# A change to a kernel

A Trainium2 kernel in raw Bass. Each change is traced through the code before it is run; then its result is given, and at the end why.

## The inputs

From the reference program:

~~~python
kernel_name = 'mk_dlrm_tower_d1_rec_r8_7e53a9'
~~~

The reference program's inputs, by name, type and shape:

~~~text
dense_ctx: float32 [1024, 16]
ids: int32 [1024, 32]
tbl_0: float32 [1250, 16]
tbl_1: float32 [1000, 16]
tbl_2: float32 [1000, 16]
tbl_3: float32 [12500, 16]
tbl_4: float32 [12500, 16]
tbl_5: float32 [1250, 16]
tbl_6: float32 [1000, 16]
tbl_7: float32 [12500, 16]
tbl_8: float32 [12500, 16]
tbl_9: float32 [1250, 16]
tbl_10: float32 [125000, 16]
tbl_11: float32 [1000, 16]
tbl_12: float32 [1250, 16]
tbl_13: float32 [125000, 16]
tbl_14: float32 [1250, 16]
tbl_15: float32 [125000, 16]
tbl_16: float32 [1250, 16]
tbl_17: float32 [125000, 16]
tbl_18: float32 [125000, 16]
tbl_19: float32 [125000, 16]
tbl_20: float32 [1000, 16]
tbl_21: float32 [1000, 16]
tbl_22: float32 [12500, 16]
tbl_23: float32 [1000, 16]
tbl_24: float32 [1250, 16]
tbl_25: float32 [1250, 16]
tbl_26: float32 [1000, 16]
tbl_27: float32 [12500, 16]
tbl_28: float32 [1000, 16]
tbl_29: float32 [1000, 16]
tbl_30: float32 [125000, 16]
tbl_31: float32 [1250, 16]
W_top1: float32 [208, 512]
b_top1: float32 [512]
W_top2: float32 [512, 256]
b_top2: float32 [256]
W_top3: float32 [256, 1]
L0_rec_W0: float32 [32, 32, 64]
L0_rec_W1: float32 [32, 64, 64]
L0_rec_W2: float32 [32, 64, 64]
~~~

## The kernel

This version passes the check below.

~~~python
from contextlib import ExitStack
import numpy as np
import concourse.bass as bass
from concourse import mybir
F32 = mybir.dt.float32
I32 = mybir.dt.int32
ALU = mybir.AluOpType
ACT = mybir.ActivationFunctionType
SUMS = 5
BATCH, FIELDS, DIM, HID = 1024, 32, 16, 64
P128 = 128
QUAD = 32
TILES = BATCH // P128
DPP = 4
PPT = DIM // DPP
PAIRS = TILES * PPT
COLS = DPP * P128
CHUNK = COLS // 2
ROT = P128 // FIELDS
L1_FULL = FIELDS // 2 // ROT
L1_TILES = L1_FULL + 1
WHEEL = FIELDS + FIELDS // 2
DVE_PAIRS = 3
MT = FIELDS // 4
GROUP = 4
GROUPS = 2 * MT // GROUP
TPC = FIELDS // PPT
TOP1, TOP2 = 512, 256
M1, M2 = TOP1 // P128, TOP2 // P128
HALF = BATCH // 2
def build_program(nc, dense_t, ids, tables, w0_fwd, w0_bwd, w1_cin, w2_cin,
                  w_top1, b_top1, w_top2, b_top2, w_top3, y_out):
    ctx = ExitStack()
    with ctx:
        def sb(name, shape, dt=F32):
            return ctx.enter_context(nc.sbuf_tensor(name, shape, dt))
        def pb(name, shape):
            return ctx.enter_context(nc.psum_tensor(name, shape, F32))
        def sem(name):
            return ctx.enter_context(nc.semaphore(name))
        ids_sb = sb("ids_sb", [P128, FIELDS], I32)
        rows = sb("rows", [P128, FIELDS, DIM])
        rows4 = sb("rows4", [P128, DIM, 4, FIELDS])
        ident = sb("ident", [P128, P128])
        x4 = sb("x4", [P128, 2, COLS])
        rot = sb("rot", [P128, 2, L1_TILES, COLS])
        z1 = sb("z1", [P128, 2, L1_TILES, COLS])
        xb = sb("xb", [P128, PPT, MT, COLS])
        z = sb("z", [P128, 2, 2, GROUP, COLS])
        r12 = sb("r12", [P128, PPT, COLS])
        r3 = sb("r3", [HID, PPT, COLS])
        r = [r12[0:HID, :, :], r12[HID:P128, :, :], r3[:, :, :]]
        zacc = [sb("zacc12", [P128, COLS]), sb("zacc3", [HID, COLS])]
        zsum = [sb("zsum12", [P128, BATCH]), sb("zsum3d", [HID + DIM, BATCH])]
        w0_sb = sb("w0_sb", [P128, L1_TILES, HID])
        w0b_sb = sb("w0b_sb", [P128, L1_FULL, HID])
        w1_sb = sb("w1_sb", [P128, 2 * MT, HID])
        w2_sb = sb("w2_sb", [P128, 2 * MT, HID])
        wt1_sb = sb("wt1_sb", [P128, 2, TOP1])
        wt2_sb = sb("wt2_sb", [P128, M1, TOP2])
        wt3_sb = sb("wt3_sb", [P128, M2])
        bt1_sb = sb("bt1_sb", [P128, M1])
        bt2_sb = sb("bt2_sb", [P128, M2])
        h1 = xb[:, 0, :, :].rearrange("p (h m) n -> p h m n", h=2)
        h2 = xb[:, 1, 0:2 * M2, :].rearrange("p (h m) n -> p h m n", h=2)
        y_sb = xb[0:1, 2, 0:2, :].rearrange("p h n -> p (h n)")
        wheel = nc.dram_tensor("wheel", (PPT, WHEEL, COLS), F32, kind="Internal").ap()
        xk = [pb(f"xk{n}", [P128, 2, COLS]) for n in (2, 3)]
        acc1 = pb("acc_l1", [P128, COLS])
        acc = [pb(f"acc_l23_{n}", [P128, COLS]) for n in range(2)]
        turned = pb("turned", [P128, COLS])
        h1_ps = [xk[0][:, 0, :], xk[0][:, 1, :], xk[1][:, 0, :], xk[1][:, 1, :]]
        h2_ps = [acc[0][:, :], acc[1][:, :]]
        y_ps = [turned[0:1, :], acc1[QUAD:QUAD + 1, :]]
        ids_loaded = [sem(f"ids_loaded{c}") for c in range(PPT)]
        gathered = [sem(f"gathered{c}") for c in range(PPT)]
        gather_let_go = sem("gather_let_go")
        ident_zero, ident_ready = sem("ident_zero"), sem("ident_ready")
        cin_w_loaded = [sem("w0_loaded"), sem("w1_loaded"), sem("w2_loaded")]
        w0_ready = sem("w0_ready")
        tower_loaded = sem("tower_loaded")
        rows_spread = sem("rows_spread")
        pair_turned = sem("pair_turned")
        x4_ready = sem("x4_ready")
        wheel_stored = [sem(f"wheel_stored{s}") for s in range(2)]
        rot_loaded = [sem(f"rot_loaded{s}") for s in range(2)]
        xb_loaded = [sem(f"xb_loaded{s}") for s in range(PPT)]
        z1_ready = sem("z1_ready")
        l1_done = sem("l1_done")
        z_ready = [sem("z2_ready"), sem("z3_ready")]
        z_used = [sem("z2_used"), sem("z3_used")]
        r_ready = [sem(f"r{n}_ready") for n in (1, 2, 3)]
        xk_ready = [sem("xk2_ready"), sem("xk3_ready")]
        summed = [sem("summed12"), sem("summed3")]
        h1_done, h1_ready = sem("h1_done"), sem("h1_ready")
        h2_done, h2_ready = sem("h2_done"), sem("h2_ready")
        y_done, y_ready, y_stored = sem("y_done"), sem("y_ready"), sem("y_stored")
        def wait(eng, s, value):
            if not isinstance(value, int) or value > 0:
                eng.wait_ge(s, value)
        def in_range(t):
            return not isinstance(t, int) or 0 <= t < PAIRS
        def alone(p):
            return in_range(p - 3) != in_range(p - 5)
        def steps(eng, step, last, first=0, peeled=2):
            for tile in range(first, peeled):
                for j in range(PPT):
                    step(tile, j)
            with eng.Fori(peeled, last + 1) as tile:
                for j in range(PPT):
                    step(tile, j)
            for tile in range(last + 1, TILES + 2):
                for j in range(PPT):
                    step(tile, j)
        block = ctx.enter_context(nc.Block())
        @block.sync
        def _(sp):
            def load_ids(tile, c):
                sp.dma_start(ids_sb[:, TPC * c:TPC * (c + 1)],
                             ids[bass.ts(tile, P128), TPC * c:TPC * (c + 1)]).then_inc(ids_loaded[c], 16)
            for c in range(PPT):
                load_ids(0, c)
            sp.dma_start(w0_sb[:, 0:L1_FULL, :], w0_fwd[:, 0:L1_FULL, :]).then_inc(cin_w_loaded[0], 16)
            sp.dma_start(w0_sb[0:FIELDS, L1_FULL, :], w0_fwd[0:FIELDS, L1_FULL, :]).then_inc(cin_w_loaded[0], 16)
            sp.dma_start(w0b_sb[:, :, :], w0_bwd).then_inc(cin_w_loaded[0], 16)
            sp.dma_start(w1_sb[:, :, :], w1_cin).then_inc(cin_w_loaded[1], 16)
            sp.dma_start(w2_sb[:, :, :], w2_cin).then_inc(cin_w_loaded[2], 16)
            for dst, src in ((wt1_sb[:, 0, :], w_top1[0:P128, :]), (wt1_sb[0:HID + DIM, 1, :], w_top1[P128:, :]),
                             (wt2_sb[:, :, :], w_top2), (wt3_sb[:, :], w_top3), (bt1_sb[:, :], b_top1),
                             (bt2_sb[:, :], b_top2), (zsum[1][HID:HID + DIM, :], dense_t)):
                sp.dma_start(dst, src).then_inc(tower_loaded, 16)
            def spread_fields(t, jj):
                wait(sp, z_ready[1], GROUPS * (t - 4) + GROUPS)
                for q in range(4):
                    src = wheel[jj, q:, :]
                    src = bass.AP(src.tensor, src.offset, [[0, QUAD], [4 * COLS, MT], [1, COLS]])
                    sp.dma_start(xb[QUAD * q:QUAD * (q + 1), jj, :, :], src).then_inc(xb_loaded[jj], 16)
            def step(tile, j):
                t = PPT * tile + j
                slot = j % 2
                if in_range(t - 2) and not (isinstance(t, int) and t < PPT + 2):
                    spread_fields(t - 2, (j - 2) % PPT)
                if in_range(t):
                    sp.wait_ge(x4_ready, t + 1)
                    sp.dma_start(wheel[j], x4[0:WHEEL, slot, :]).then_inc(wheel_stored[slot], 16)
                    sp.wait_ge(wheel_stored[slot], 16 * (2 * tile + j // 2 + 1))
                    for g in range(ROT):
                        tiles = L1_TILES if g == 0 else L1_FULL
                        src = wheel[j, g:, :]
                        src = bass.AP(src.tensor, src.offset, [[COLS, FIELDS], [ROT * COLS, tiles], [1, COLS]])
                        sp.dma_start(rot[FIELDS * g:FIELDS * (g + 1), slot, 0:tiles, :], src)\
                            .then_inc(rot_loaded[slot], 16)
                if isinstance(t, int) and 1 <= t <= PPT:
                    spread_fields(t - 1, (j - 1) % PPT)
                c = (j + 2) % PPT
                nxt = tile + (1 if j < 2 else 2)
                if not isinstance(nxt, int) or nxt < TILES:
                    sp.wait_ge(gathered[c], 16 * TPC * nxt)
                    load_ids(nxt, c)
            for c in range(2):
                sp.wait_ge(gathered[c], 16 * TPC)
                load_ids(1, c)
            steps(sp, step, TILES - 3)
            sp.wait_ge(y_ready, 2)
            sp.dma_start(y_out, y_sb).then_inc(y_stored, 16)
            sp.wait_ge(y_stored, 16)
        @block.gpsimd
        def _(pool):
            def gather(tile, c):
                pool.wait_ge(ids_loaded[c], 16 * (tile + 1))
                wait(pool, rows_spread, PPT * tile)
                pool.sem_inc(gather_let_go, 1)
                for n in range(TPC * c, TPC * (c + 1)):
                    pool.indirect_dma_start(
                        out=rows[:, n, :], out_offset=None, in_=tables[n],
                        in_offset=bass.IndirectOffsetOnAxis(ap=ids_sb[:, n:n + 1], axis=0),
                    ).then_inc(gathered[c], 16)
            def dim_sum(n, tile, jj):
                if jj == 0:
                    return
                t = PPT * tile + jj
                out, zs = (r12, zsum[0]) if n == 0 else (r3, zsum[1][0:HID, :])
                pool.wait_ge(r_ready[n + 1], t + 1)
                wait(pool, summed[n], SUMS * tile + jj - 1)
                first = out[:, 0, :] if jj == 1 else zacc[n][:, :]
                pool.tensor_tensor(zacc[n][:, :], first, out[:, jj, :], ALU.add).then_inc(summed[n], 1)
                if jj == PPT - 1:
                    pool.wait_ge(summed[n], SUMS * tile + 3)
                    pool.tensor_tensor(zacc[n][:, 0:CHUNK], zacc[n][:, 0:CHUNK], zacc[n][:, CHUNK:COLS], ALU.add)\
                        .then_inc(summed[n], 1)
                    pool.wait_ge(summed[n], SUMS * tile + 4)
                    pool.tensor_tensor(zs[:, bass.ts(tile, P128)], zacc[n][:, 0:P128], zacc[n][:, P128:CHUNK], ALU.add)\
                        .then_inc(summed[n], 1)
            pool.memset(ident[:, :], 0.0).then_inc(ident_zero, 1)
            pool.wait_ge(ident_zero, 1)
            pool.affine_select(out=ident[:, :], in_=ident[:, :], compare_op=ALU.not_equal, fill=1.0, base=0,
                               pattern=[[-1, P128]], channel_multiplier=1).then_inc(ident_ready, 1)
            for c in range(PPT):
                gather(0, c)
            def step(tile, j):
                t = PPT * tile + j - 1
                if in_range(t) and not (isinstance(t, int) and t < DVE_PAIRS):
                    slot = (j - 1) % 2
                    if isinstance(t, int) and t == DVE_PAIRS:
                        pool.wait_ge(z1_ready, 2 * DVE_PAIRS)
                    pool.wait_ge(rot_loaded[slot], 16 * ROT * (2 * tile + (j - 1) // 2 + 1))
                    pool.wait_ge(x4_ready, t + 1)
                    wait(pool, l1_done, t - 1)
                    pool.tensor_tensor(z1[:, slot, 0:L1_FULL, :],
                                       x4[:, slot, :].unsqueeze(1).broadcast_to([P128, L1_FULL, COLS]),
                                       rot[:, slot, 0:L1_FULL, :], ALU.mult).then_inc(z1_ready, 1)
                    pool.tensor_tensor(z1[0:FIELDS, slot, L1_FULL, :], x4[0:FIELDS, slot, :],
                                       rot[0:FIELDS, slot, L1_FULL, :], ALU.mult).then_inc(z1_ready, 1)
                if not isinstance(tile, int) or tile + 1 < TILES:
                    gather(tile + 1, j)
                for n in range(2):
                    lag = 4 + 2 * n
                    i, jj = tile + (j - lag) // PPT, (j - lag) % PPT
                    if not isinstance(i, int) or 0 <= i < TILES:
                        dim_sum(n, i, jj)
            steps(pool, step, TILES - 2)
        @block.scalar
        def _(act):
            def spread_rows(tile):
                for c in range(PPT):
                    act.wait_ge(gathered[c], 16 * TPC * (tile + 1))
                wait(act, pair_turned, PPT * tile)
                for jj in range(PPT):
                    dims = slice(DPP * jj, DPP * (jj + 1))
                    src = rows[:, :, dims].rearrange("p m d -> p d m").unsqueeze(2).broadcast_to([P128, DPP, 4, FIELDS])
                    nc.scalar.activation(rows4[:, dims, :, :], src, ACT.Copy).then_inc(rows_spread, 1)
            def relu(n, tile, jj, done, done_at, sums, halves):
                act.wait_ge(done, done_at)
                wait(act, summed[n // 2], SUMS * (tile - 1) + max(jj, 1))
                if halves:
                    for c in range(2):
                        last = nc.scalar.activation(r[n][:, jj, CHUNK * c:CHUNK * (c + 1)],
                                                    sums[HID * c:HID * (c + 1), 0:CHUNK], ACT.Relu)
                else:
                    side = HID * (n - 1)
                    last = nc.scalar.activation(r[n][:, jj, :], sums[side:side + HID, :], ACT.Relu)
                last.then_inc(r_ready[n], 1)
            def spread(n, t, jj, u):
                act.wait_ge(r_ready[n], t + 1)
                wait(act, z_ready[n], GROUPS * (t - 1) + GROUPS // 2 * (u + 1))
                if u == 0:
                    for q in (0, 2):
                        last = nc.scalar.activation(xk[n][QUAD * q:QUAD * (q + 2), 0, :], r[n][:, jj, :], ACT.Copy)
                else:
                    for q in range(4):
                        k0 = QUAD * ((q + 1) % 2)
                        last = nc.scalar.activation(xk[n][QUAD * q:QUAD * (q + 1), 1, :], r[n][k0:k0 + QUAD, jj, :],
                                                    ACT.Copy)
                last.then_inc(xk_ready[n], 1)
            def to_sbuf(p, tile, j):
                slot = j % 2
                act.wait_ge(pair_turned, p + 1)
                wait(act, z1_ready, 2 * (p - 2) + 2)
                wait(act, xb_loaded[j], 16 * 4 * tile)
                nc.scalar.activation(x4[:, slot, :], turned[:, :], ACT.Copy).then_inc(x4_ready, 1)
            nc.scalar.preload_act_table(ACT.Relu)
            spread_rows(0)
            def step(tile, j):
                p = PPT * tile + j
                t1, t2 = p - 2, p - 4
                if in_range(t1):
                    relu(0, tile + (j - 2) // PPT, (j - 2) % PPT, l1_done, t1 + 1, acc1, True)
                    if isinstance(t1, int) and t1 == 2:
                        spread_rows(1)
                    spread(0, t1, (j - 2) % PPT, 0)
                if in_range(t2):
                    spread(1, t2, j, 0)
                if in_range(p):
                    to_sbuf(p, tile, j)
                if in_range(t1):
                    spread(0, t1, (j - 2) % PPT, 1)
                if in_range(t2):
                    spread(1, t2, j, 1)
                if j == PPT - 1 and (not isinstance(tile, int) or tile + 1 < TILES):
                    spread_rows(tile + 1)
                t = p - 3
                if in_range(t):
                    relu(1, tile + (j - 3) // PPT, (j - 3) % PPT, z_used[0], GROUPS * (t + 1), acc[j % 2], alone(p))
                t = p - 5
                if in_range(t):
                    relu(2, tile + (j - 5) // PPT, (j - 5) % PPT, z_used[1], GROUPS * (t + 1), acc[j % 2], alone(p))
            for p in range(3):
                to_sbuf(p, 0, p)
            relu(0, 0, 0, l1_done, 1, acc1, True)
            spread(0, 0, 0, 0)
            spread(0, 0, 0, 1)
            to_sbuf(3, 0, 3)
            relu(0, 0, 1, l1_done, 2, acc1, True)
            spread(0, 1, 1, 0)
            spread(0, 1, 1, 1)
            relu(1, 0, 0, z_used[0], GROUPS, acc[1], True)
            steps(act, step, TILES - 2, first=1, peeled=3)
            act.wait_ge(tower_loaded, 16 * 7)
            for half in range(2):
                for m in range(M1):
                    act.wait_ge(h1_done, M1 * half + m + 1)
                    nc.scalar.activation(h1[:, half, m, :], h1_ps[m], ACT.Relu, bias=bt1_sb[:, m:m + 1])\
                        .then_inc(h1_ready, 1)
            for half in range(2):
                for m in range(M2):
                    act.wait_ge(h2_done, M2 * half + m + 1)
                    nc.scalar.activation(h2[:, half, m, :], h2_ps[m], ACT.Relu, bias=bt2_sb[:, m:m + 1])\
                        .then_inc(h2_ready, 1)
            for half in range(2):
                act.wait_ge(y_done, half + 1)
                nc.scalar.activation(y_sb[:, HALF * half:HALF * (half + 1)], y_ps[half], ACT.Copy).then_inc(y_ready, 1)
        @block.vector
        def _(dve):
            dve.wait_ge(cin_w_loaded[0], 48)
            for lo, hi, a in ((QUAD, 2 * QUAD, 0), (2 * QUAD, P128, 0), (0, P128, 1)):
                b = L1_FULL if a else 1
                nc.vector.tensor_tensor(w0_sb[lo:hi, a:b, :], w0_sb[lo:hi, a:b, :], w0b_sb[lo:hi, a:b, :],
                                        ALU.add).then_inc(w0_ready, 1)
            def products(n, t, s, tile_s, g):
                u, v0 = g // 2, GROUP * (g % 2)
                if g == 0:
                    dve.wait_ge(xb_loaded[s], 16 * 4 * (tile_s + 1))
                if g % 2 == 0:
                    dve.wait_ge(xk_ready[n], 2 * t + u + 1)
                wait(dve, z_used[n], GROUPS * t + g - 1)
                nc.vector.tensor_tensor(z[:, n, g % 2, :, :], xb[:, s, v0:v0 + GROUP, :],
                                        xk[n][:, u, :].unsqueeze(1).broadcast_to([P128, GROUP, COLS]),
                                        ALU.mult).then_inc(z_ready[n], 1)
            def first_products(t, slot):
                dve.wait_ge(rot_loaded[slot], 16 * ROT * (t // 2 + 1))
                dve.wait_ge(x4_ready, t + 1)
                wait(dve, l1_done, t - 1)
                nc.vector.tensor_tensor(z1[:, slot, 0:L1_FULL, :],
                                        x4[:, slot, :].unsqueeze(1).broadcast_to([P128, L1_FULL, COLS]),
                                        rot[:, slot, 0:L1_FULL, :], ALU.mult).then_inc(z1_ready, 1)
                nc.vector.tensor_tensor(z1[0:FIELDS, slot, L1_FULL, :], x4[0:FIELDS, slot, :],
                                        rot[0:FIELDS, slot, L1_FULL, :], ALU.mult).then_inc(z1_ready, 1)
            def step(tile, j):
                for g in range(GROUPS):
                    for n, lag in ((0, 3), (1, 5)):
                        t = PPT * tile + j - lag
                        if in_range(t):
                            products(n, t, (j - lag) % PPT, tile + (j - lag) // PPT, g)
            first_products(0, 0)
            first_products(1, 1)
            for g in range(GROUPS):
                products(0, 0, 0, 0, g)
            first_products(2, 0)
            steps(dve, step, TILES - 1, first=1)
        @block.tensor
        def _(pe):
            pe.wait_ge(ident_ready, 1)
            def layer1(t, slot, tiles=range(L1_TILES)):
                if tiles[0] == 0:
                    pe.wait_ge(z1_ready, 2 * t + 2)
                    wait(pe, r_ready[0], t)
                for k in tiles:
                    rows_k = P128 if k < L1_FULL else FIELDS
                    for c in range(2):
                        last = nc.tensor.matmul(acc1[HID * c:HID * (c + 1), 0:CHUNK], w0_sb[0:rows_k, k, :],
                                                z1[0:rows_k, slot, k, CHUNK * c:CHUNK * (c + 1)],
                                                start=k == 0, stop=k == L1_TILES - 1)
                if tiles[-1] == L1_TILES - 1:
                    last.then_inc(l1_done, 1)
            weights = (w1_sb, w2_sb)
            def both_layers(p, bank, g):
                pe.wait_ge(z_ready[0], GROUPS * (p - 3) + g + 1)
                pe.wait_ge(z_ready[1], GROUPS * (p - 5) + g + 1)
                for v in range(GROUP):
                    k = GROUP * g + v
                    for n in range(2):
                        last = nc.tensor.matmul(acc[bank][HID * n:HID * (n + 1), :], weights[n][:, k, :],
                                                z[:, n, g % 2, v, :], start=k == 0, stop=k == 2 * MT - 1)
                        if v == GROUP - 1:
                            last.then_inc(z_used[n], 1)
            def one_layer(n, t, bank, g):
                pe.wait_ge(z_ready[n], GROUPS * t + g + 1)
                for v in range(GROUP):
                    k = GROUP * g + v
                    for c in range(2):
                        last = nc.tensor.matmul(acc[bank][HID * c:HID * (c + 1), 0:CHUNK], weights[n][:, k, :],
                                                z[:, n, g % 2, v, CHUNK * c:CHUNK * (c + 1)],
                                                start=k == 0, stop=k == 2 * MT - 1)
                last.then_inc(z_used[n], 1)
            def turn(p, j):
                pe.wait_ge(rows_spread, p + 1)
                wait(pe, x4_ready, p)
                for d in range(DPP):
                    last = nc.tensor.transpose(turned[:, P128 * d:P128 * (d + 1)],
                                               rows4[:, DPP * j + d, :, :].rearrange("p g m -> p (g m)"), ident[:, :])
                last.then_inc(pair_turned, 1)
            def step(tile, j):
                p = PPT * tile + j
                if in_range(p - 3) or in_range(p - 5):
                    wait(pe, r_ready[1], min(p - 4, PAIRS) if isinstance(p, int) else p - 4)
                    wait(pe, r_ready[2], p - 6)
                for g in range(GROUPS):
                    if g < GROUPS - 1 and in_range(p - 2):
                        layer1(p - 2, j % 2, range(2 * g, min(2 * g + 2, L1_TILES)))
                    if g == GROUPS - 1 and in_range(p):
                        turn(p, j)
                    if in_range(p - 3) and in_range(p - 5):
                        both_layers(p, j % 2, g)
                    elif in_range(p - 3):
                        one_layer(0, p - 3, j % 2, g)
                    elif in_range(p - 5):
                        one_layer(1, p - 5, j % 2, g)
            for p in range(3):
                turn(p, p)
            pe.wait_ge(w0_ready, 3)
            layer1(0, 0)
            turn(3, 3)
            layer1(1, 1)
            pe.wait_ge(cin_w_loaded[1], 16)
            pe.wait_ge(cin_w_loaded[2], 16)
            for g in range(GROUPS):
                one_layer(0, 0, 1, g)
            steps(pe, step, TILES - 1, first=1)
            pe.wait_ge(tower_loaded, 16 * 7)
            for half in range(2):
                cols = slice(HALF * half, HALF * (half + 1))
                for n in range(2):
                    pe.wait_ge(summed[n], SUMS * (TILES // 2) * (half + 1))
                for m in range(M1):
                    if half == 0:
                        pe.wait_ge(z_ready[m // 2], GROUPS * PAIRS)
                    else:
                        pe.wait_ge(h1_ready, m + 1)
                    ms = slice(P128 * m, P128 * (m + 1))
                    nc.tensor.matmul(h1_ps[m], wt1_sb[:, 0, ms], zsum[0][:, cols], start=True, stop=False)
                    nc.tensor.matmul(h1_ps[m], wt1_sb[0:HID + DIM, 1, ms], zsum[1][:, cols], start=False, stop=True)\
                        .then_inc(h1_done, 1)
            for half in range(2):
                for m in range(M2):
                    if half == 0:
                        pe.wait_ge(r_ready[2], PAIRS)
                    else:
                        pe.wait_ge(h2_ready, m + 1)
                    for k in range(M1):
                        pe.wait_ge(h1_ready, M1 * half + k + 1)
                        last = nc.tensor.matmul(h2_ps[m], wt2_sb[:, k, P128 * m:P128 * (m + 1)], h1[:, half, k, :],
                                                start=k == 0, stop=k == M1 - 1)
                    last.then_inc(h2_done, 1)
            pe.wait_ge(x4_ready, PAIRS)
            for k in range(M2):
                for half in range(2):
                    pe.wait_ge(h2_ready, M2 * half + k + 1)
                    last = nc.tensor.matmul(y_ps[half], wt3_sb[:, k:k + 1], h2[:, half, k, :], start=k == 0, stop=k == M2 - 1)
                    if k == M2 - 1:
                        last.then_inc(y_done, 1)
def rotated(w):
    m = np.arange(FIELDS)[None, :, None]
    s = np.arange(ROT)[:, None, None] + ROT * np.arange(L1_TILES)[None, None, :]
    other = (m + s) % FIELDS
    fwd = w[m, other].reshape(P128, L1_TILES, HID)
    bwd = w[other, m].reshape(P128, L1_TILES, HID)[:, :L1_FULL]
    return np.ascontiguousarray(fwd), np.ascontiguousarray(bwd)
def interleaved(w):
    q = np.arange(4)[:, None, None, None]
    hh = np.arange(QUAD)[None, :, None, None]
    u = np.arange(2)[None, None, :, None]
    v = np.arange(MT)[None, None, None, :]
    out = w[4 * v + q, QUAD * ((q + u) % 2) + hh]
    return np.ascontiguousarray(out.reshape(P128, 2 * MT, HID))
def kernel(**inputs):
    import concourse.bacc as bacc
    from concourse.bass_utils import run_bass_kernel_spmd
    a = {k: np.asarray(v) for k, v in inputs.items()}
    w0_fwd, w0_bwd = rotated(a["L0_rec_W0"])
    arrays = {
        "dense_t": np.ascontiguousarray(a["dense_ctx"].T),
        "ids": a["ids"],
        "w0_fwd": w0_fwd, "w0_bwd": w0_bwd,
        "w1_cin": interleaved(a["L0_rec_W1"]), "w2_cin": interleaved(a["L0_rec_W2"]),
        "w_top1": a["W_top1"],
        "b_top1": np.ascontiguousarray(a["b_top1"].reshape(M1, P128).T),
        "w_top2": np.ascontiguousarray(a["W_top2"].reshape(M1, P128, TOP2).transpose(1, 0, 2)),
        "b_top2": np.ascontiguousarray(a["b_top2"].reshape(M2, P128).T),
        "w_top3": np.ascontiguousarray(a["W_top3"].reshape(M2, P128).T),
    }
    for n in range(FIELDS):
        arrays[f"tbl_{n}"] = a[f"tbl_{n}"]
    nc = bacc.Bacc("TRN2", target_bir_lowering=False, num_devices=1)
    aps = {k: nc.dram_tensor(k, v.shape, mybir.dt.from_np(v.dtype), kind="ExternalInput").ap()
           for k, v in arrays.items()}
    y = nc.dram_tensor("y", (1, BATCH), F32, kind="ExternalOutput").ap()
    build_program(nc, aps["dense_t"], aps["ids"], [aps[f"tbl_{n}"] for n in range(FIELDS)],
                  aps["w0_fwd"], aps["w0_bwd"], aps["w1_cin"], aps["w2_cin"], aps["w_top1"],
                  aps["b_top1"], aps["w_top2"], aps["b_top2"], aps["w_top3"], y)
    result = run_bass_kernel_spmd(nc, [arrays], core_ids=[0])
    return result.results[0]["y"].reshape(BATCH, 1)
~~~

## The check

Each version is built for the chip and then run in the instruction-level simulator with its race detector on. The run must end, and the outputs must be finite and agree with the reference within bounds. A version can fail by a data race, a semaphore race, a deadlock, NaN or inf, wrong values, a read of memory that it has not written, or a refusal by the build. The simulator fills memory that was never written with NaN and refuses most reads of bytes that still belong to an earlier tile.

## Change 1, to the kernel above

~~~diff
--- before.py
+++ after.py
@@ -69,6 +69,7 @@
         acc1 = pb("acc_l1", [P128, COLS])
         acc = [pb(f"acc_l23_{n}", [P128, COLS]) for n in range(2)]
         turned = pb("turned", [P128, COLS])
+        rot0_ps = [xk[0][:, 0, :], xk[0][:, 1, :], xk[1][:, 0, :], xk[1][:, 1, :], acc[0][0:FIELDS, :]]
         h1_ps = [xk[0][:, 0, :], xk[0][:, 1, :], xk[1][:, 0, :], xk[1][:, 1, :]]
         h2_ps = [acc[0][:, :], acc[1][:, :]]
         y_ps = [turned[0:1, :], acc1[QUAD:QUAD + 1, :]]
@@ -81,6 +82,7 @@
         tower_loaded = sem("tower_loaded")
         rows_spread = sem("rows_spread")
         pair_turned = sem("pair_turned")
+        first_rot_turned = sem("first_rot_turned")
         x4_ready = sem("x4_ready")
         wheel_stored = [sem(f"wheel_stored{s}") for s in range(2)]
         rot_loaded = [sem(f"rot_loaded{s}") for s in range(2)]
@@ -144,14 +146,14 @@
                     sp.wait_ge(x4_ready, t + 1)
                     sp.dma_start(wheel[j], x4[0:WHEEL, slot, :]).then_inc(wheel_stored[slot], 16)
                     sp.wait_ge(wheel_stored[slot], 16 * (2 * tile + j // 2 + 1))
-                    for g in range(ROT):
+                    for g in range(ROT if not isinstance(t, int) or t > 0 else 0):
                         tiles = L1_TILES if g == 0 else L1_FULL
                         src = wheel[j, g:, :]
                         src = bass.AP(src.tensor, src.offset, [[COLS, FIELDS], [ROT * COLS, tiles], [1, COLS]])
                         sp.dma_start(rot[FIELDS * g:FIELDS * (g + 1), slot, 0:tiles, :], src)\
                             .then_inc(rot_loaded[slot], 16)
-                if isinstance(t, int) and 1 <= t <= PPT:
-                    spread_fields(t - 1, (j - 1) % PPT)
+                if isinstance(t, int) and t < PPT:
+                    spread_fields(t, j)
                 c = (j + 2) % PPT
                 nxt = tile + (1 if j < 2 else 2)
                 if not isinstance(nxt, int) or nxt < TILES:
@@ -203,7 +205,7 @@
                     slot = (j - 1) % 2
                     if isinstance(t, int) and t == DVE_PAIRS:
                         pool.wait_ge(z1_ready, 2 * DVE_PAIRS)
-                    pool.wait_ge(rot_loaded[slot], 16 * ROT * (2 * tile + (j - 1) // 2 + 1))
+                    pool.wait_ge(rot_loaded[slot], 16 * ROT * (2 * tile + (j - 1) // 2 + slot))
                     pool.wait_ge(x4_ready, t + 1)
                     wait(pool, l1_done, t - 1)
                     pool.tensor_tensor(z1[:, slot, 0:L1_FULL, :],
@@ -221,11 +223,12 @@
             steps(pool, step, TILES - 2)
         @block.scalar
         def _(act):
-            def spread_rows(tile):
-                for c in range(PPT):
-                    act.wait_ge(gathered[c], 16 * TPC * (tile + 1))
-                wait(act, pair_turned, PPT * tile)
-                for jj in range(PPT):
+            def spread_rows(tile, pairs=range(PPT)):
+                if pairs[0] == 0:
+                    for c in range(PPT):
+                        act.wait_ge(gathered[c], 16 * TPC * (tile + 1))
+                    wait(act, pair_turned, PPT * tile)
+                for jj in pairs:
                     dims = slice(DPP * jj, DPP * (jj + 1))
                     src = rows[:, :, dims].rearrange("p m d -> p d m").unsqueeze(2).broadcast_to([P128, DPP, 4, FIELDS])
                     nc.scalar.activation(rows4[:, dims, :, :], src, ACT.Copy).then_inc(rows_spread, 1)
@@ -259,7 +262,6 @@
                 wait(act, xb_loaded[j], 16 * 4 * tile)
                 nc.scalar.activation(x4[:, slot, :], turned[:, :], ACT.Copy).then_inc(x4_ready, 1)
             nc.scalar.preload_act_table(ACT.Relu)
-            spread_rows(0)
             def step(tile, j):
                 p = PPT * tile + j
                 t1, t2 = p - 2, p - 4
@@ -284,8 +286,12 @@
                 t = p - 5
                 if in_range(t):
                     relu(2, tile + (j - 5) // PPT, (j - 5) % PPT, z_used[1], GROUPS * (t + 1), acc[j % 2], alone(p))
-            for p in range(3):
-                to_sbuf(p, 0, p)
+            spread_rows(0, range(2))
+            to_sbuf(0, 0, 0)
+            spread_rows(0, range(2, PPT))
+            to_sbuf(1, 0, 1)
+            act.wait_ge(wheel_stored[0], 16)
+            to_sbuf(2, 0, 2)
             relu(0, 0, 0, l1_done, 1, acc1, True)
             spread(0, 0, 0, 0)
             spread(0, 0, 0, 1)
@@ -327,7 +333,7 @@
                                         xk[n][:, u, :].unsqueeze(1).broadcast_to([P128, GROUP, COLS]),
                                         ALU.mult).then_inc(z_ready[n], 1)
             def first_products(t, slot):
-                dve.wait_ge(rot_loaded[slot], 16 * ROT * (t // 2 + 1))
+                dve.wait_ge(rot_loaded[slot], 16 * ROT * (t // 2 + slot))
                 dve.wait_ge(x4_ready, t + 1)
                 wait(dve, l1_done, t - 1)
                 nc.vector.tensor_tensor(z1[:, slot, 0:L1_FULL, :],
@@ -341,11 +347,21 @@
                         t = PPT * tile + j - lag
                         if in_range(t):
                             products(n, t, (j - lag) % PPT, tile + (j - lag) // PPT, g)
-            first_products(0, 0)
-            first_products(1, 1)
+                    if isinstance(tile, int) and PPT * tile + j == PPT and g == 1:
+                        first_products(2, 0)
+            dve.wait_ge(x4_ready, 1)
+            dve.wait_ge(first_rot_turned, 1)
+            for n in range(2):
+                last = nc.vector.tensor_tensor(z1[:, 0, 2 * n:2 * n + 2, :],
+                                               x4[:, 0, :].unsqueeze(1).broadcast_to([P128, 2, COLS]),
+                                               xk[n][:, :, :], ALU.mult)
+            last.then_inc(z1_ready, 1)
+            nc.vector.tensor_tensor(z1[0:FIELDS, 0, L1_FULL, :], x4[0:FIELDS, 0, :], rot0_ps[L1_FULL],
+                                    ALU.mult).then_inc(z1_ready, 1)
             for g in range(GROUPS):
                 products(0, 0, 0, 0, g)
-            first_products(2, 0)
+                if g == 1:
+                    first_products(1, 1)
             steps(dve, step, TILES - 1, first=1)
         @block.tensor
         def _(pe):
@@ -395,7 +411,10 @@
                     wait(pe, r_ready[1], min(p - 4, PAIRS) if isinstance(p, int) else p - 4)
                     wait(pe, r_ready[2], p - 6)
                 for g in range(GROUPS):
-                    if g < GROUPS - 1 and in_range(p - 2):
+                    if isinstance(tile, int) and p == PPT:
+                        if g == 2:
+                            layer1(2, 0)
+                    elif g < GROUPS - 1 and in_range(p - 2):
                         layer1(p - 2, j % 2, range(2 * g, min(2 * g + 2, L1_TILES)))
                     if g == GROUPS - 1 and in_range(p):
                         turn(p, j)
@@ -405,15 +424,25 @@
                         one_layer(0, p - 3, j % 2, g)
                     elif in_range(p - 5):
                         one_layer(1, p - 5, j % 2, g)
-            for p in range(3):
-                turn(p, p)
+            turn(0, 0)
+            for k in range(L1_TILES):
+                for d in range(DPP):
+                    copies = rows4[:, d, 0:2, :].rearrange("p g m -> p (g m)")
+                    for g in range(ROT if k < L1_FULL else 1):
+                        shift = ROT * k + g
+                        last = nc.tensor.matmul(rot0_ps[k][FIELDS * g:FIELDS * (g + 1), P128 * d:P128 * (d + 1)],
+                                                copies[:, shift:shift + FIELDS], ident[:, :], start=True, stop=True)
+            last.then_inc(first_rot_turned, 1)
+            turn(1, 1)
+            turn(2, 2)
             pe.wait_ge(w0_ready, 3)
             layer1(0, 0)
             turn(3, 3)
-            layer1(1, 1)
             pe.wait_ge(cin_w_loaded[1], 16)
             pe.wait_ge(cin_w_loaded[2], 16)
             for g in range(GROUPS):
+                if g == 2:
+                    layer1(1, 1)
                 one_layer(0, 0, 1, g)
             steps(pe, step, TILES - 1, first=1)
             pe.wait_ge(tower_loaded, 16 * 7)
~~~

### Trace

1. The hunks, in order.
 - `rot0_ps` names four banks of `xk[0]`/`xk[1]` plus `acc[0][0:FIELDS, :]`.
 - `first_rot_turned` is a new semaphore.
 - SP issues no `rot` loads at t=0. `spread_fields(t, j)` moves into its own step for t<4.
 - Pool's `rot_loaded` target ends in `+ slot` instead of `+ 1`.
 - `spread_rows` takes `pairs`. Act's prologue is interleaved and gains a wait on `wheel_stored[0]`.
 - DVE's `first_products` target also ends in `+ slot`. Pair 0 reads PSUM, pair 1 moves after g=1 of pair 0, and pair 2 moves into step p=4.
 - PE puts `layer1(2, 0)` at g=2 of p=4, adds the rotation matmuls after `turn(0, 0)`, and moves `layer1(1, 1)` between groups 1 and 2.

2. Values of the rotation. The old load put `wheel[0, g+m+4k]` at `rot[32g+m, 0, k]`, which is field (g+m+4k) mod 32. The new matmul has `copies[:, shift:shift+FIELDS]` (128x32) as stationary operand and `ident` (128x128) as moving one. Its output [32,128] has row m equal to field `shift+m` with shift = 4k+g, in the column block of dim d.
 - The largest shift is 16 (k=4, g=0), so the slice ends at 48, within the 64 columns of two copies.
 - For d=0..3, `rows4[:, d]` are the dims of pair 0. The values are the same.

3. Legality. Each output starts at partition 0, 32, 64 or 96 with M=32 and 128 columns of one bank. `rot0_ps[4]` is used only for g=0.
 - `start=True` on four column blocks of one bank raises the question of whether a later start destroys an earlier block. The Trainium skill's PSUM page says `first_mm` clears bits over bank and quadrant but leaves data. Nothing accumulates here, so each block stands.
 - DVE reads `xk[n][:, :, :]`, [128,2,512], with x4 in SBUF, so there is one PSUM input. The skill's advanced-details page allows one instruction to read several banks. All four quadrants of k=0..3 are written before the read, and only partitions 0..31 of k=4 are read.

4. Do the rotation matmuls read written `rows4`? `turn(0, 0)` waits `rows_spread` ≥ 1, and that first activation writes dims 0..3 in all four copies. Act then writes only other dims. Tile 1 rewrites dims 0..3 after `pair_turned` ≥ 4, which follows these matmuls on PE. `ident` is covered by `ident_ready`. This closes.

5. Reuse of the borrowed banks. DVE waits `first_rot_turned` ≥ 1, carried by the last matmul, and matmuls complete in program order per the TensorE page.
 - Act first writes `xk[0]` in `spread(0,0,0,0)`, after `l1_done` ≥ 1. That comes from `layer1(0)`, which waits `z1_ready` ≥ 2.
 - The two increments sit on the n=1 product and on the 32-partition product. The n=0 product carries none, so is it covered? VectorE is strict FIFO, and the VectorE page says the next op starts only when the pipe empties, or slightly earlier where not held. Its held model is about quadrants, and that start is not itself a completion fence. However, z1_ready reaches 2 only with the completion of the third product, two instructions after n=0 on a single in-order datapath. The same shape is used on Act in `spread`, whose first activations carry no increment. No read of n=0's output precedes that point.
 - `xk[1]` is first rewritten later on Act. `acc[0]` is rewritten by PE at p=4, after `layer1(0)` has passed `z1_ready` ≥ 2. No two engines meet in a bank.

6. x4 slot 0. Formerly z1 of pair 0 needed the `rot` loads, which needed the wheel store. That chain is gone, so could `to_sbuf(2)` overwrite x4 while the t=0 store still reads it? `act.wait_ge(wheel_stored[0], 16)` stands right before it, and the next store on that semaphore needs `x4_ready` ≥ 3, so the value 16 can mean only t=0. DVE's read of x4 is covered by `z1_ready` ≥ 2. For p=3, `z1_ready` ≥ 4 implies `rot_loaded[1]` ≥ 64 and so the store of t=1.

7. `rot_loaded` counts. Slot 0 now gets loads at t=2,4,6,…; slot 1 at t=1,3,5,….
 - DVE: t=1 wants 64·(0+1)=64; t=2 wants 64·(1+0)=64. Both match.
 - Pool: t=3 is tile 1, j=0, (j-1)//2=-1, slot 1, giving 64·(2-1+1)=128, the loads of t=1,3.
 - t=4 gives 64·2=128 (t=2,4). t=5 gives 64·3=192 (t=1,3,5). t=6 gives 192 (t=2,4,6).
 - t=31 is tile 8, j=0: 64·(16-1+1)=1024, sixteen odd pairs. t=30 is tile 7, j=3: 64·15=960, fifteen even pairs without 0. All match.
 - Slot 0 is reloaded at t=4 after `x4_ready` ≥ 5, which implies `z1_ready` ≥ 6 and so the read of pair 2.

8. Wheel and xb. Spreads t=0..3 run at their own step; the steady branch begins at t=6 with pair 4, so no pair is lost or doubled. The `z_ready[1]` target is at most 0 for t≤3. `wheel[0]` is stored again at t=4 after `to_sbuf(4)` waited `xb_loaded[0]` ≥ 64. The t=0 spread follows the `wheel_stored` wait.

9. Prologue liveness.
 - Act spreads jj=0,1; PE turns pair 0; Act copies it, spreads jj=2,3. PE's `turn(1)` needs `rows_spread` 2 and `x4_ready` 1. `turn(2)` needs 3 and 2. All are reached. Pool's `gather(1, 0)` needs `rows_spread` 4, which arrives before `to_sbuf(1)`.
 - DVE forms z1(0); Act copies pair 2; PE runs `layer1(0)`, then `turn(3)` on `x4_ready` 3. Act runs relu, both spreads, then `to_sbuf(3)` on `z1_ready` ≥ 4.
 - That needs DVE's pair-0 products g=0,1, which need only `xk_ready` 1 and `xb_loaded[0]` 64, then `first_products(1, 1)`. No cycle there.
 - PE runs groups 0,1, then `layer1(1, 1)` on `z1_ready` 4 and `r_ready[0]` 1, while DVE g=2 waits `z_used[0]` ≥ 1. Already given. Act's second relu gets `l1_done` 2, and its u=1 spread waits `z_ready[0]` ≥ 4, which DVE and PE reach without it.

10. Step p=4. DVE products of pair 1, g=0,1, want `xk_ready` 3 and `z_used[0]` 3 and 4, all from the prologue; then `first_products(2, 0)` waits `l1_done` ≥ 1. PE runs groups 0,1, then `layer1(2, 0)` on `z1_ready` 6 and `r_ready[0]` 2. Act's relu for t1=2 waits `l1_done` 3, spreads tile 1 on `pair_turned` 4, then PE's `turn(4)` at g=3 finds `rows_spread` 5 and `x4_ready` 4.
 - PE's group 2 before it needs DVE g=2, which wants `xk_ready` 4 and `z_used[0]` 5. Both exist.
 - Pool's t=3 waits `z1_ready` ≥ 6, all of DVE's increments, so the two producers stay separated. Tile 1 is a Python int on both DVE and PE, so both special branches are emitted exactly once. Later steps are unchanged.

11. Weighing. No step leaves a fault standing. The riskiest new accesses are DVE's reads of the borrowed `xk` and `acc[0]` banks, closed by `dve.wait_ge(first_rot_turned, 1)` before and by `pe.wait_ge(z1_ready, 2 * t + 2)` in `layer1(0, 0)` after. The lost x4 ordering is restored by `act.wait_ge(wheel_stored[0], 16)`. A residual doubt is the n=0 product without its own increment. The forecast is a pass.

Verdict before the run: it passes the check (chance of passing: 88 in 100).

### Result

The version passed the check.

## Why change 1 passed

A near version failed with a data race:

~~~text
RaceCondition: Single-core race (core 0)
WRITE(x4) without proper synchronization with prior op READ(x4) that updates wheel_stored0 to 16, but this WRITE only waited on wheel_stored0 >= 0. The prior op is SDMA packets on HWDGE queue of SP (qSPDynamicHW) engines 0,1,2,3,4,5,6,7,8,9,10,11,12,13,14,15 (#18 on engine 0).
Prior Instruction I-73 :  SP DMACopy wait:S[x4_ready]>=1 out=[dt.float32@wheel_set:[[512, 48], [1, 512]]] in=[dt.float32@x4_set:[[1024, 48], [1, 512]]] queue=qSPDynamicHW mode=Copy oob_is_err=True cce_op=AluOpType.bypass single_packet=False ant_dge_precooked=True  update:S[wheel_stored0]+=16
[cut]
~~~

From that version to this one:

~~~diff
--- before.py
+++ after.py
@@ -291,4 +291,5 @@
             spread_rows(0, range(2, PPT))
             to_sbuf(1, 0, 1)
+            act.wait_ge(wheel_stored[0], 16)
             to_sbuf(2, 0, 2)
             relu(0, 0, 0, l1_done, 1, acc1, True)
~~~

Pair 0 no longer reads `rot`: the loop bound becomes `ROT if not isinstance(t, int) or t > 0 else 0`, and the Vector engine multiplies `x4` by banks that PE filled. That removes an ordering that the earlier kernel got without stating it. There, `to_sbuf(2, 0, 2)` waited for `z1_ready` at 2. Those products had waited for `rot_loaded[0]`, and SP issued those loads only after `wheel_stored[0]` reached 16, so the store had finished reading `x4` slot 0.

Now `z1_ready` at 2 says nothing about that store, and pair 2 writes slot 0 again. The added line `act.wait_ge(wheel_stored[0], 16)`, just before `to_sbuf(2, 0, 2)`, restores the order. The near version differs by that line alone. Its message names a write of `x4` that had waited only for `wheel_stored0 >= 0`, against I-73, the store of 48 rows from `x4`.

The deciding rule follows from the message: an engine's write over bytes that an earlier SP DMA reads must be ordered, by its own wait or through a chain of waits, after the completion of that DMA. The DMA page of the Trainium skill adds that only the full 16 means all data has landed.

Slot 1 needs no such line: `to_sbuf(3, 0, 3)` waits for `z1_ready` at 4, whose pair-1 products wait for `rot_loaded[1]` at 64, and so for the store of t=1.

The trace in hindsight. The forecast was right. Step 6 decided it: it found the lost chain for `x4` slot 0 and named the wait that replaces it, which the near version's message confirms. Recounted: `to_sbuf(2)` waits for `z1_ready` 2, `to_sbuf(3)` for 4; Pool's `rot_loaded` targets are 128 at t=3 and t=4, 192 at t=5 and t=6, 960 at t=30 and 1024 at t=31. The doubt kept in steps 5 and 11, the n=0 product without its own increment, is settled for the checker; on a chip it is not run. Step 5 leaned partly on a like shape in `spread`, which is not itself a proof.

To carry over. When a change lets a consumer skip a DMA round trip, list each buffer whose reuse was ordered only through that round trip, and check that its next writer now waits for the completion of the DMA that reads it.
